# Moving the split point of the second layer's per-batch pipeline around the expert phase, and redistributing the mixture combine steps over the remaining turns

A Trainium2 kernel in raw Bass, reviewed for correctness before it was run.

## The reference

~~~python
import numpy as np
import jax
import jax.numpy as jnp
def _softmax(x, axis=-1):
    return jax.nn.softmax(x, axis=axis)
def _gelu(x):
    return jax.nn.gelu(x, approximate=True)
def _silu(x):
    return jax.nn.silu(x)
def _sigmoid(x):
    return jax.nn.sigmoid(x)
def _layernorm(x, axis=-1, eps=1e-05):
    m = jnp.mean(x, axis=axis, keepdims=True)
    v = jnp.var(x, axis=axis, keepdims=True)
    return (x - m) / jnp.sqrt(v + eps)
def _scatter_add(tgt, idx, src, axis=0):
    return tgt.at[idx].add(src)
def _segment_sum(src, seg, n):
    return jax.ops.segment_sum(src, seg, n)
kernel_name = 'mk_recurrent_d2_jaxref_r4_1934f0'
def setup_inputs(seed: int=0):
    np.random.seed(seed)
    _w = jnp.asarray
    def _L0_attn_setup():
        import jax, jax.numpy as jnp
        import numpy as np
        B, T, D_IN, D_OUT, NH = (4, 512, 256, 256, 16)
        HD = D_OUT // NH
        SCALE = 1.0 / float(np.sqrt(HD))
        key = jax.random.key(seed)
        k1, k2, k3 = jax.random.split(key, 3)
        x = jax.random.normal(k1, (B, T, D_IN), dtype=jnp.float32)
        w_qkv = jax.random.normal(k2, (3 * D_OUT, D_IN), dtype=jnp.float32) / np.sqrt(D_IN)
        w_out = jax.random.normal(k3, (D_OUT, D_OUT), dtype=jnp.float32) / np.sqrt(D_OUT)
        return {'x': x, 'w_qkv': w_qkv, 'w_out': w_out}
    _L0_attn_in = _L0_attn_setup()
    def _L0_ffn_setup():
        import jax, jax.numpy as jnp
        import numpy as np
        DIM = 256
        HIDDEN = 768
        SCALE = 1.0 / 127.0
        def _dequant(w_int, dtype):
            return w_int.astype(dtype) * jnp.asarray(SCALE, dtype)
        key = jax.random.key(seed)
        k_x, k_g, k_u, k_d = jax.random.split(key, 4)
        x = jax.random.normal(k_x, (4, 512, DIM), dtype=jnp.float32)
        w_gate = jax.random.randint(k_g, (HIDDEN, DIM), -127, 128, dtype=jnp.int32)
        w_up = jax.random.randint(k_u, (HIDDEN, DIM), -127, 128, dtype=jnp.int32)
        w_down = jax.random.randint(k_d, (DIM, HIDDEN), -127, 128, dtype=jnp.int32)
        return {'x': x, 'w_gate': w_gate, 'w_up': w_up, 'w_down': w_down}
    _L0_ffn_in = _L0_ffn_setup()
    def _L1_attn_setup():
        import jax, jax.numpy as jnp
        import numpy as np
        from jax import lax
        D_MODEL = 256
        SEQ_LEN = 2048
        ORDER = 2
        BATCH = 2
        def _hyena_fwd(x, in_proj_w, in_proj_b, short_w, short_b, fw1, fb1, fw2, fb2, fw3, fb3, out_w, out_b):
            B, L, C = x.shape
            proj = (x @ in_proj_w + in_proj_b).reshape(B, L, C, ORDER + 1)
            v = proj[..., 0]
            x_branches = [proj[..., i] for i in range(1, ORDER + 1)]
            vc = v.transpose(0, 2, 1)
            vc = lax.conv_general_dilated(vc, short_w, window_strides=(1,), padding=((1, 1),), feature_group_count=C, dimension_numbers=('NCH', 'OIH', 'NCH'))
            v = (vc + short_b[None, :, None]).transpose(0, 2, 1)
            pos = jnp.linspace(0.0, 1.0, L, dtype=x.dtype)[:, None]
            h = jax.nn.gelu(pos @ fw1 + fb1, approximate=False)
            h = jax.nn.gelu(h @ fw2 + fb2, approximate=False)
            coefs = (h @ fw3 + fb3).reshape(L, C, ORDER)
            n = 2 * L
            v_fft = jnp.fft.rfft(v, n=n, axis=1)
            output = v
            for i in range(ORDER):
                h_fft = jnp.fft.rfft(coefs[:, :, i], n=n, axis=0)
                conv = jnp.fft.irfft(v_fft * h_fft[None], n=n, axis=1)[:, :L, :]
                output = x_branches[i] * conv
            return output @ out_w + out_b
        key = jax.random.key(seed)
        ks = jax.random.split(key, 16)
        s = 0.02
        return {'x': jax.random.normal(ks[0], (BATCH, SEQ_LEN, D_MODEL), jnp.float32), 'in_proj_w': jax.random.normal(ks[1], (D_MODEL, D_MODEL * (ORDER + 1)), jnp.float32) * s, 'in_proj_b': jax.random.normal(ks[2], (D_MODEL * (ORDER + 1),), jnp.float32) * s, 'short_w': jax.random.normal(ks[3], (D_MODEL, 1, 3), jnp.float32) * 0.5, 'short_b': jax.random.normal(ks[4], (D_MODEL,), jnp.float32) * s, 'fw1': jax.random.normal(ks[5], (1, 64), jnp.float32) * 0.5, 'fb1': jax.random.normal(ks[6], (64,), jnp.float32) * s, 'fw2': jax.random.normal(ks[7], (64, 128), jnp.float32) * 0.1, 'fb2': jax.random.normal(ks[8], (128,), jnp.float32) * s, 'fw3': jax.random.normal(ks[9], (128, D_MODEL * ORDER), jnp.float32) * 0.05, 'fb3': jax.random.normal(ks[10], (D_MODEL * ORDER,), jnp.float32) * s, 'out_w': jax.random.normal(ks[11], (D_MODEL, D_MODEL), jnp.float32) * s, 'out_b': jax.random.normal(ks[12], (D_MODEL,), jnp.float32) * s}
    _L1_attn_in = _L1_attn_setup()
    def _L1_ffn_setup():
        import jax, jax.numpy as jnp
        import numpy as np
        B, S, D, DO = (4, 512, 256, 256)
        E, K = (20, 2)
        key = jax.random.key(seed)
        ks = jax.random.split(key, 6)
        sc_d = 1.0 / np.sqrt(D)
        sc_h = 1.0 / np.sqrt(D // 4)
        return {'x': jax.random.normal(ks[0], (B, S, D), jnp.float32), 'wg1': jax.random.normal(ks[1], (D, D // 4), jnp.float32) * sc_d, 'bg1': jnp.zeros((D // 4,), jnp.float32), 'wg2': jax.random.normal(ks[2], (D // 4, 2 * E), jnp.float32) * sc_h, 'bg2': jnp.zeros((2 * E,), jnp.float32), 'We': jax.random.normal(ks[3], (E, D, DO), jnp.float32) * sc_d, 'be': jnp.zeros((E, DO), jnp.float32)}
    _L1_ffn_in = _L1_ffn_setup()
    _d = {'L0_attn_x': _L0_attn_in['x'], 'L0_attn_w_qkv': _L0_attn_in['w_qkv'], 'L0_attn_w_out': _L0_attn_in['w_out'], 'L0_ffn_w_gate': _L0_ffn_in['w_gate'], 'L0_ffn_w_up': _L0_ffn_in['w_up'], 'L0_ffn_w_down': _L0_ffn_in['w_down'], 'L1_attn_in_proj_w': _L1_attn_in['in_proj_w'], 'L1_attn_in_proj_b': _L1_attn_in['in_proj_b'], 'L1_attn_short_w': _L1_attn_in['short_w'], 'L1_attn_short_b': _L1_attn_in['short_b'], 'L1_attn_fw1': _L1_attn_in['fw1'], 'L1_attn_fb1': _L1_attn_in['fb1'], 'L1_attn_fw2': _L1_attn_in['fw2'], 'L1_attn_fb2': _L1_attn_in['fb2'], 'L1_attn_fw3': _L1_attn_in['fw3'], 'L1_attn_fb3': _L1_attn_in['fb3'], 'L1_attn_out_w': _L1_attn_in['out_w'], 'L1_attn_out_b': _L1_attn_in['out_b'], 'L1_ffn_wg1': _L1_ffn_in['wg1'], 'L1_ffn_bg1': _L1_ffn_in['bg1'], 'L1_ffn_wg2': _L1_ffn_in['wg2'], 'L1_ffn_bg2': _L1_ffn_in['bg2'], 'L1_ffn_We': _L1_ffn_in['We'], 'L1_ffn_be': _L1_ffn_in['be']}
    _x0 = _d['L0_attn_x']
    _d['L0_attn_x'] = jax.random.normal(jax.random.fold_in(jax.random.key(seed), 1), (8, 512, 256), dtype=_x0.dtype)
    del _x0
    return _d
def reference(L0_attn_x, L0_attn_w_qkv, L0_attn_w_out, L0_ffn_w_gate, L0_ffn_w_up, L0_ffn_w_down, L1_attn_in_proj_w, L1_attn_in_proj_b, L1_attn_short_w, L1_attn_short_b, L1_attn_fw1, L1_attn_fb1, L1_attn_fw2, L1_attn_fb2, L1_attn_fw3, L1_attn_fb3, L1_attn_out_w, L1_attn_out_b, L1_ffn_wg1, L1_ffn_bg1, L1_ffn_wg2, L1_ffn_bg2, L1_ffn_We, L1_ffn_be):
    def _L0_attn_ref(x, w_qkv, w_out):
        import jax, jax.numpy as jnp
        import numpy as np
        B, T, D_IN, D_OUT, NH = (4, 512, 256, 256, 16)
        HD = D_OUT // NH
        SCALE = 1.0 / float(np.sqrt(HD))
        b, t, _ = x.shape
        qkv = jnp.einsum('btd,ed->bte', x, w_qkv)
        qkv = qkv.reshape(b, t, 3, NH, HD)
        q, k, v = jnp.moveaxis(qkv, 2, 0)
        scores = jnp.einsum('bqhd,bkhd->bhqk', q, k) * SCALE
        causal_bias = (1.0 - jnp.tril(jnp.ones((t, t), dtype=x.dtype))) * -10000.0
        scores = scores + causal_bias
        attn = jax.nn.softmax(scores, axis=-1)
        out = jnp.einsum('bhqk,bkhd->bqhd', attn, v)
        out = out.reshape(b, t, D_OUT)
        return jnp.einsum('btd,ed->bte', out, w_out)
    def _L0_ffn_ref(x, w_gate, w_up, w_down):
        import jax, jax.numpy as jnp
        import numpy as np
        DIM = 256
        HIDDEN = 768
        SCALE = 1.0 / 127.0
        def _dequant(w_int, dtype):
            return w_int.astype(dtype) * jnp.asarray(SCALE, dtype)
        wg = _dequant(w_gate, x.dtype)
        wu = _dequant(w_up, x.dtype)
        wd = _dequant(w_down, x.dtype)
        gate = jnp.einsum('bsd,hd->bsh', x, wg)
        up = jnp.einsum('bsd,hd->bsh', x, wu)
        h = jax.nn.silu(gate) * up
        return jnp.einsum('bsh,dh->bsd', h, wd)
    def _L1_attn_ref(x, in_proj_w, in_proj_b, short_w, short_b, fw1, fb1, fw2, fb2, fw3, fb3, out_w, out_b):
        import jax, jax.numpy as jnp
        import numpy as np
        from jax import lax
        D_MODEL = 256
        SEQ_LEN = 2048
        ORDER = 2
        BATCH = 2
        def _hyena_fwd(x, in_proj_w, in_proj_b, short_w, short_b, fw1, fb1, fw2, fb2, fw3, fb3, out_w, out_b):
            B, L, C = x.shape
            proj = (x @ in_proj_w + in_proj_b).reshape(B, L, C, ORDER + 1)
            v = proj[..., 0]
            x_branches = [proj[..., i] for i in range(1, ORDER + 1)]
            vc = v.transpose(0, 2, 1)
            vc = lax.conv_general_dilated(vc, short_w, window_strides=(1,), padding=((1, 1),), feature_group_count=C, dimension_numbers=('NCH', 'OIH', 'NCH'))
            v = (vc + short_b[None, :, None]).transpose(0, 2, 1)
            pos = jnp.linspace(0.0, 1.0, L, dtype=x.dtype)[:, None]
            h = jax.nn.gelu(pos @ fw1 + fb1, approximate=False)
            h = jax.nn.gelu(h @ fw2 + fb2, approximate=False)
            coefs = (h @ fw3 + fb3).reshape(L, C, ORDER)
            n = 2 * L
            v_fft = jnp.fft.rfft(v, n=n, axis=1)
            output = v
            for i in range(ORDER):
                h_fft = jnp.fft.rfft(coefs[:, :, i], n=n, axis=0)
                conv = jnp.fft.irfft(v_fft * h_fft[None], n=n, axis=1)[:, :L, :]
                output = x_branches[i] * conv
            return output @ out_w + out_b
        return _hyena_fwd(x, in_proj_w, in_proj_b, short_w, short_b, fw1, fb1, fw2, fb2, fw3, fb3, out_w, out_b)
    def _L1_ffn_ref(x, wg1, bg1, wg2, bg2, We, be):
        import jax, jax.numpy as jnp
        import numpy as np
        B, S, D, DO = (4, 512, 256, 256)
        E, K = (20, 2)
        Bv, Sv, Dv = x.shape
        xf = x.reshape(-1, Dv)
        h = jax.nn.gelu(xf @ wg1 + bg1, approximate=False)
        logits = (xf @ 0.0 + (h @ wg2 + bg2))[:, :E] if False else (h @ wg2 + bg2)[:, :E]
        probs = jax.nn.softmax(logits, axis=-1)
        top_vals, top_idx = jax.lax.top_k(probs, K)
        N = xf.shape[0]
        gates = jnp.zeros((N, E), xf.dtype).at[jnp.arange(N)[:, None], top_idx].set(top_vals)
        def body(y, eb):
            We_e, be_e, g_e = eb
            return (y + g_e[:, None] * (xf @ We_e + be_e), None)
        y0 = jnp.zeros((N, be.shape[-1]), xf.dtype)
        y, _ = jax.lax.scan(body, y0, (We, be, gates.T))
        return y.reshape(Bv, Sv, -1)
    x = L0_attn_x
    xn = _layernorm(x, axis=-1)
    s = _L0_attn_ref(xn, L0_attn_w_qkv, L0_attn_w_out)
    g = _silu(_L0_ffn_ref(xn, L0_ffn_w_gate, L0_ffn_w_up, L0_ffn_w_down))
    x = x + s * g
    xn = _layernorm(x, axis=-1)
    s = _L1_attn_ref(xn, L1_attn_in_proj_w, L1_attn_in_proj_b, L1_attn_short_w, L1_attn_short_b, L1_attn_fw1, L1_attn_fb1, L1_attn_fw2, L1_attn_fb2, L1_attn_fw3, L1_attn_fb3, L1_attn_out_w, L1_attn_out_b)
    g = _silu(_L1_ffn_ref(xn, L1_ffn_wg1, L1_ffn_bg1, L1_ffn_wg2, L1_ffn_bg2, L1_ffn_We, L1_ffn_be))
    x = x + s * g
    return x
_drawn_inputs = setup_inputs
def setup_inputs(seed=0):
    import zlib
    import numpy as np
    out = dict(_drawn_inputs(seed))
    spreads = {'L1_ffn_bg1': (0.0, 0.1), 'L1_ffn_bg2': (0.0, 0.1), 'L1_ffn_be': (0.0, 0.1)}
    factors = {}
    for name, (base, spread) in spreads.items():
        noise = np.random.default_rng([zlib.crc32(name.encode()), seed]).standard_normal(out[name].shape)
        drawn = base * np.exp(spread * noise) if base else spread * noise
        out[name] = jnp.asarray(drawn.astype(out[name].dtype))
    for name, factor in factors.items():
        out[name] = (out[name] * factor).astype(out[name].dtype)
    return out
~~~

## The kernel before

This version passed the check below.

Parts that the change does not touch are left out, as marked.

~~~python
import math
import numpy as np
import concourse.bass as bass
from concourse import mybir
from contextlib import ExitStack
F32 = mybir.dt.float32
F32R = mybir.dt.float32r
F16 = mybir.dt.float16
I32 = mybir.dt.int32
U32 = mybir.dt.uint32
ALU = mybir.AluOpType
ACT = mybir.ActivationFunctionType
AX = mybir.AxisListType
P = 128
B, T, C = 8, 512, 256
NT = T // P
CC = C // P
NH, HD = 16, 16
NG, GH = 4, 4
SCALE = 1.0 / math.sqrt(HD)
FF = 768
NF = FF // P
QSCALE = 1.0 / 127.0
EPS = 1e-5
MASK = -10000.0 / SCALE
KS = 96
HG = 64
NE, TOPK = 20, 2
NBLK = B * T * TOPK // P + NE
CAP = B * T + P
NROWS = NE * CAP + NE * P
FQ = 512
NQ = FQ // P
HI, LO = 0, 1
EARLY = 3
FIRST_HALF = 3
ZW = 448
M0 = 64
PAIRS = ((HI, HI), (HI, LO), (LO, HI))
Q_PARTS, K_PARTS = zip(*PAIRS)
# ... lines 41 to 44 left out
def program(nc, x, wqkvT, woutT, wguT, wdT, wg1, bg1, wg2, bg2, winT, bin_, short, wo2, bo2, fw1, fb1, fw2, fb2,
            fw3, fb3, We, be, ident_c, ramp_c, pos_c, dft_c, idft_c, out):
    x1_rows = nc.dram_tensor("x1_rows", (B, T, C), F32, kind="Internal").ap()
    xn2T_parts = nc.dram_tensor("xn2T_parts", (B, P, 2, CC, T), F32, kind="Internal").ap()
    qk_parts = nc.dram_tensor("qk_parts", (2, 2, P, 2, T), F32, kind="Internal").ap()
    slots_in = nc.dram_tensor("slots_in", (NROWS, C), F32, kind="Internal").ap()
    slots_out = nc.dram_tensor("slots_out", (NBLK * P, C), F32, kind="Internal").ap()
    ctx = ExitStack()
    with ctx:
        sem = lambda name: ctx.enter_context(nc.semaphore(name))
        cursor = [-(-nc.sbuf_base // 32) * 32]
        def size(shape, dt):
            n = 2 if dt == F16 else 4
            for s in shape[1:]:
                n *= s
# ... lines 60 to 107 left out
        V = keep("V", [P, NT, NH, 2 * HD])
        G = keep("G", [P, NT, C])
# ... lines 110 to 143 left out
        PS = ctx.enter_context(nc.psum_tensor("PS", [P, 8, T], F32))
# ... lines 145 to 198 left out
        S = {n: sem("s_" + n) for n in names.split()}
        UNITS = ((3, (0, 1), 512), (3, (2, 3), 512), (2, (0, 1), 384), (2, (2, 3), 384),
                 (1, (0, 1, 2, 3), 256), (0, (0, 1, 2, 3), 128))
        NU = len(UNITS)
        BANK = (0, 2, 4, 6, 4, 6)
        PIECES = (((0, 0, 0),), ((1, 0, 512), (3, 384, 896)), ((2, 0, 1024),))
        WIDTH = (512, 512, 256)
        COL = {0: 0, 1: 512, 2: 1024, 3: 896}
        def slot_of(g, u):
            if g == 0:
                return 2 if u % 2 == 0 else 4
            return 2 * (((NU + 1) * g + u + 1) % 2)
        def scores_of_unit(slot, u):
# ... lines 212 to 222 left out
        STACKED = 16 * 7
        def up_to(b):
            return min(b, B) if isinstance(b, int) else b
        ROUTE_STEPS = 16
        def route_step(dve, b, n, ins, wait=True):
# ... lines 228 to 254 left out
        with nc.Block() as block:
# ... lines 256 to 327 left out
            def _(pe):
# ... lines 329 to 389 left out
                def down(b, first):
                    for t in range(NT):
# ... lines 392 to 398 left out
                        for i in range(NF):
                            if t == 0:
                                pe.wait_ge(S["h_hi"], NF * b + i + 1)
                                if i < NF - 1:
                                    pe.wait_ge(S["h_lo"], (NF - 1) * b + i + 1)
                                else:
                                    pe.wait_ge(S["h_lo_last"], b + 1)
                            for part in (HI, LO):
# ... lines 407 to 430 left out
                def counts(b, bank):
                    pe.wait_ge(S["cnt"], b + 1)
                    of = lambda t, n: cnt[:, t:t + n, :].rearrange("p t e -> p (t e)")
                    for t in range(NT):
                        pe.matmul(PS[:, bank, C + NE * t:C + NE * NT], ones16[:, :] if t else before[:, :], of(0, NT - t),
                                  start=t == 0, stop=t == NT - 1, skip_group_check=True)
                    for t in range(NT):
# ... lines 438 to 440 left out
                def unit(b, g, u):
# ... lines 442 to 454 left out
                    elif u == 1:
                        pe.wait_ge(S["mrow_sb"], NG * b + g)
                    else:
                        pe.wait_ge(S["maxed"], NU * (NG * b + g) + u - 1)
                    qt, heads, keys = UNITS[u]
                    places, _ = scores_of_unit(slot, u)
                    a_bank = 1 if keys > 256 else T // keys
                    for n, (j, out) in enumerate(zip(heads, places)):
                        hd = GH * g + j
# ... lines 464 to 546 left out
                def sequence(b, first=False, last=False):
# ... lines 548 to 554 left out
                    unit(b, 0, 1)
                    qk_tiles = iter(()) if last else iter(range(4))
                    for u in range(2, NU + 1):
                        if not last and u != 4:
# ... lines 559 to 588 left out
            def _(act):
# ... lines 590 to 593 left out
                def split_qk(b):
                    for m in range(4):
# ... lines 596 to 598 left out
                        act.wait_ge(S["qk_ps"], 4 * b + m + 1)
                        dst = khl if m % 2 else qhl
                        act.activation(dst[:, m // 2, HI, :], PS[:, m % 2, :], ACT.Copy).then_inc(S["qk_hi"], 1)
                def keep_v(b):
# ... lines 603 to 711 left out
            def _(dve):
                NORM_X = (xin, stats, mv, veps, rstd, xn, "ln_var", "ln_std", "ln_done")
                NORM_X1 = (xres, stats2, mv2, veps2, rstd2, xn2, "ln2_var", "ln2_std", "ln2_done")
                def norm_stats(b, norm):
                    src, st, _, _, _, _, var_sem, _, _ = norm
                    if norm is NORM_X:
                        dve.wait_ge(S["x_in"], 16 * (b + 1))
                    else:
                        dve.wait_ge(S["x1_sb"], b + 1)
                    for t in range(NT):
# ... lines 722 to 748 left out
                def split_qk(b, tiles):
                    for m in tiles:
                        dve.wait_ge(S["qk_hi"], 4 * b + m + 1)
                        dst = khl if m % 2 else qhl
                        dve.tensor_tensor(dst[:, m // 2, LO, :], PS[:, m % 2, :], f(dst[:, m // 2, HI, :]),
                                          ALU.subtract).then_inc(S["qk_lo"], 1)
# ... lines 755 to 991 left out
        HA = keep("HA", [P, 2, 2, C])
        HB = keep("HB", [P, 2, 2, C])
        HN = keep("HN", [P, 2, 2, C])
# ... lines 995 to 1003 left out
        Z = keep("Z", [P, 2, NQ, C])
# ... lines 1005 to 1038 left out
        U = {n: sem("u_" + n) for n in """xT_in edges vx_ps vx_sb conv0 conv tr v2_hi v2_lo vf_ps vf_sb
# ... lines 1040 to 1043 left out
        PLAN_STEPS = 21
# ... lines 1045 to 1060 left out
                                 (fb2c[:, :], fb2), (fw3s[:, :], fw3),
                                 (fb3b[:, :], fb3.partition_broadcast(P)),
                                 (st_f[:, :, :], dft_c.rearrange("(c p) n -> p c n", p=P))):
                    sp.dma_start(dst, src).then_inc(m_in, 16)
                for dst, src in ((st_i[:, :, :], idft_c.rearrange("(c p) n -> p c n", p=P)),
                                 (st_win[:, :, :], winT.rearrange("(c p) n -> p c n", p=P)),
                                 (Wo2[:, :, :], wo2.rearrange("(c p) n -> p c n", p=P)),
                                 (bo2b[:, :], bo2.partition_broadcast(P)), (binc[:, :], bin_),
                                 (shortc[:, :, :], short)):
                    sp.dma_start(dst, src).then_inc(t_in, 16)
                sp.dma_start(f(xT[:, :, :, :]), xn2T_parts[0]).then_inc(U["xT_in"], 16)
            @block.gpsimd
            def _(pool):
                pool.memset(ones[:, :], 1.0).then_inc(r_pool, 1)
                pool.memset(vt[:, :, 0:1], 0.0)
                pool.memset(vt[:, :, T + 1:T + 2], 0.0)
                pool.wait_ge(t_in, 16 * 6)
                for n, (w, src) in enumerate(((Inv, st_i), (Win, st_win))):
                    pool.wait_ge(t_hi, n + 2)
                    pool.tensor_tensor(w[:, LO, :, :], src[:, :, :], f(w[:, HI, :, :]), ALU.subtract)
            @block.scalar
            def _(act):
                act.wait_ge(m_in, 16 * 8)
                act.wait_ge(f_ps, 1)
                act.activation(h1s[:, :], PS[0:64, 4, :], ACT.Gelu, bias=fb1c[:, 0:1]).then_inc(f_sb, 1)
                act.activation(Fwd[:, HI, :, :], st_f[:, :, :], ACT.Copy).then_inc(t_hi, 1)
                act.wait_ge(f_ps, 2)
                act.activation(h2s[:, :], PS[:, 5, :], ACT.Gelu, bias=fb2c[:, 0:1]).then_inc(f_sb, 1)
                act.wait_ge(f_cf, 1)
                act.activation(v2[:, HI, :, :], Z[:, 0, :, :], ACT.Copy).then_inc(f_hi, 1)
                act.wait_ge(t_in, 16 * 6)
                for hi, src in ((Inv, st_i), (Win, st_win)):
                    act.activation(hi[:, HI, :, :], src[:, :, :], ACT.Copy).then_inc(t_hi, 1)
                for half in range(2):
                    act.wait_ge(f_ps, 4 + 2 * half)
                    act.activation(HA[:, half, :, :].rearrange("p a c -> p (a c)"), PS[:, 4 + 2 * half, :], ACT.Copy
                                   ).then_inc(h_sb, 1)
                    act.activation(HN[:, half, :, :].rearrange("p a c -> p (a c)"), PS[:, 4 + 2 * half, :], ACT.Copy
                                   ).then_inc(h_sb, 1)
                    act.wait_ge(f_ps, 5 + 2 * half)
                    act.activation(HB[:, half, :, :].rearrange("p a c -> p (a c)"), PS[:, 5 + 2 * half, :], ACT.Copy
                                   ).then_inc(h_sb, 1)
            @block.tensor
            def _(pe):
                pe.wait_ge(m_in, 16 * 8)
                pe.matmul(PS[0:64, 4, :], fw1s[:, :], posr[:, :], start=True, stop=True).then_inc(f_ps, 1)
                pe.wait_ge(f_sb, 1)
                pe.matmul(PS[:, 5, :], fw2s[:, :], h1s[:, :], start=True, stop=True).then_inc(f_ps, 1)
                pe.wait_ge(f_sb, 2)
                for t in range(NT):
                    last = pe.matmul(PS[:, 6 + t // 2, C * (t % 2):C * (t % 2) + C], h2s[:, P * t:P * t + P], fw3s[:, :],
                                     start=True, stop=True)
                last.then_inc(f_ps, 1)
                pe.wait_ge(f_lo, 1)
                transform(pe, v2, 4, f_ps)
                pe.wait_ge(r_pool, 1)
                pe.wait_ge(r_dve, PLAN_STEPS)
                for n in range(2):
                    last = pe.matmul(PS[:, 2, 128 * n:128 * n + NBLK], ones[:, :], spread[:, n, :], start=True, stop=True)
                last.then_inc(r_ps, 1)
            @block.vector
            def _(dve):
                made = [0]
                def step(ins):
                    made[0] += 1
                    ins.then_inc(r_dve, 1)
                    dve.wait_ge(r_dve, made[0])
                for part in range(2):
                    ranks(dve, B - 1, 0, part)
                dve.tensor_copy(last_row[:, :], next_row[:, :])
                step(dve.tensor_tensor(per[:, 3, :], next_row[:, :], first_row[:, :], ALU.subtract))
                step(dve.tensor_scalar(peri[:, 0, :], per[:, 3, :], float(P - 1), None, ALU.add))
                step(dve.tensor_scalar(peri[:, 1, :], peri[:, 0, :], 7, None, ALU.arith_shift_right))
                step(dve.tensor_copy(per[:, 0, :], peri[:, 1, :]))
                step(dve.tensor_copy(per[:, 1, :], per[:, 0, :]))
                a, z = 1, 2
                for d in (1, 2, 4, 8, 16):
                    dve.tensor_copy(per[:, z, 0:d], per[:, a, 0:d])
                    step(dve.tensor_tensor(per[:, z, d:NE], per[:, a, d:NE], per[:, a, 0:NE - d], ALU.add))
                    a, z = z, a
                step(dve.tensor_scalar(per[:, 4, :], per[:, a, :], tile_col[:, 0:1], None, ALU.is_le))
                step(dve.tensor_tensor(per[:, 5, :], per[:, 4, :], per[:, 0, :], ALU.mult))
                step(dve.tensor_reduce(out=col[:, 0:1], in_=per[:, 4, :], op=ALU.add, axis=AX.X))
                step(dve.tensor_reduce(out=col[:, 1:2], in_=per[:, 5, :], op=ALU.add, axis=AX.X))
                step(dve.tensor_tensor(col[:, 1:2], tile_col[:, 0:1], col[:, 1:2], ALU.subtract))
                step(dve.tensor_scalar(col[:, 1:2], col[:, 1:2], float(P), None, ALU.mult))
                step(dve.scalar_tensor_tensor(out=col[:, 1:2], in0=col[:, 0:1], scalar=float(CAP), in1=col[:, 1:2],
                                              op0=ALU.mult, op1=ALU.add))
                step(dve.tensor_tensor(per[:, 6, :], per[:, a, :], per[:, 0, :], ALU.subtract))
                step(dve.scalar_tensor_tensor(out=shift[:, :], in0=per[:, 6, :], scalar=-float(P), in1=first_row[:, :],
                                              op0=ALU.mult, op1=ALU.add))
                for n in range(2):
                    step(dve.tensor_scalar(spread[:, n, :], ident[:, 0:NBLK], col[:, n:n + 1], None, ALU.mult))
                assert made[0] == PLAN_STEPS
                dve.wait_ge(f_ps, 3)
                for n in range(2):
                    last = dve.tensor_tensor(Z[:, 0, 2 * n:2 * n + 2, :], PS[:, 6 + n, :].rearrange("p (t c) -> p t c", t=2),
                                             fb3b[:, :].unsqueeze(1).to_broadcast([P, 2, C]), ALU.add)
                last.then_inc(f_cf, 1)
                dve.wait_ge(t_hi, 1)
                dve.tensor_tensor(Fwd[:, LO, :, :], st_f[:, :, :], f(Fwd[:, HI, :, :]), ALU.subtract)
                dve.wait_ge(f_hi, 1)
                dve.tensor_tensor(v2[:, LO, :, :], Z[:, 0, :, :], f(v2[:, HI, :, :]), ALU.subtract).then_inc(f_lo, 1)
                dve.wait_ge(h_sb, 6)
                step(dve.tensor_copy(HN[0:1, :, 0, :], HB[0:1, :, 0, :]))
                dve.memset(HB[0:1, :, 0, :], 0.0)
                dve.wait_ge(r_ps, 1)
                dve.tensor_scalar(block_expert[:, :], PS[:, 2, 0:NBLK], float(NE - 1), None, ALU.min)
                dve.tensor_copy(block_row[:, :], PS[:, 2, 128:128 + NBLK])
        ND = 20
        MID = 1
        def x2_of(b, m):
            return s2[:, NT * b + 2 * m:NT * b + 2 * m + 2, :].rearrange("p t c -> p (t c)")
        def products(pe, out, lhs, rhs, chunks, stop=True):
            n, last = len(PAIRS) * chunks, None
            for c in range(chunks):
                for i, j in PAIRS:
                    n -= 1
                    last = pe.matmul(out, lhs(i, c), rhs(j, c), start=last is None, stop=stop and n == 0,
                                     skip_group_check=not stop)
            return last
        def project(pe, b):
            pe.wait_ge(U["xT_in"], 16 * (b + 1))
            at_least(pe, U["vf_sb"], 4 * b)
            for m in range(4):
                products(pe, PS[:, m, :], lambda i, c: Win[:, i, c, P * m:P * m + P],
                         lambda j, c: xT[:, j, c, :], CC).then_inc(U["vx_ps"], 1)
        def transposes(pe, b):
            pe.wait_ge(U["conv"], 4 * (b + 1))
            if b > 0:
                at_least(pe, U["s_sb"], 2 * (b - 1))
            for t in range(NT):
                for m in range(CC):
                    o = C * (t % 2) + P * m
                    last = pe.transpose(PS[:, 4 + t // 2, o:o + P], cv[:, 0, m, P * t:P * t + P], ident[:, :])
            last.then_inc(U["tr"], 1)
        def forward(pe, b):
            pe.wait_ge(U["v2_lo"], b + 1)
            pe.wait_ge(U["vx_sb"], 4 * (b + 1))
            transform(pe, v2, 0, U["vf_ps"])
        def back_whole(pe, b):
            pe.wait_ge(U["z_lo"], 2 * b + 1)
            at_least(pe, U["o_sb"], 2 * b)
            for m in range(CC):
                products(pe, PS[:, 6 + m, :], lambda i, c: Zs[:, i, 0, c, P * m:P * m + P],
                         lambda j, c: Inv[:, j, c, :], NQ, stop=False)
        def back_mixed(pe, b):
            pe.wait_ge(U["z_lo"], 2 * (b + 1))
            for m in range(CC):
                n = 0
                for c in range(NQ):
                    for i, j in PAIRS:
                        n += 1
                        last = pe.matmul(PS[:, 6 + m, T // 2:T], Zs[:, i, 1, c, P * m:P * m + P],
                                         Inv[:, j, c, 0:T // 2], start=False, stop=n == 3 * NQ,
                                         skip_group_check=True)
                last.then_inc(U["y_ps"], 1)
        def project_out(pe, b, last):
            pe.wait_ge(U["o_sb"], 2 * (b + 1))
            pe.wait_ge(U["v2_lo"], B if last else b + 2)
            if last:
                pe.wait_ge(U["s_sb"], 2 * b)
            for t in range(NT):
                for c in range(CC):
                    ins = pe.matmul(PS[:, 4 + t // 2, C * (t % 2):C * (t % 2) + C],
                                    o32[:, c, P * t:P * t + P], Wo2[:, c, :], start=c == 0, stop=c == CC - 1)
                if t % 2:
                    ins.then_inc(U["s_ps"], 1)
        def projected(act, b, tiles):
            for m in tiles:
                act.wait_ge(U["vx_ps"], 4 * b + m + 1)
                if m < 2:
                    at_least(act, U["conv"], 4 * b)
                dst = vt[:, m, 1:T + 1] if m < 2 else x2_of(b, m - 2)
                act.activation(dst, PS[:, m, :], ACT.Identity, bias=binc[:, m:m + 1]).then_inc(U["vx_sb"], 1)
        def first_tap(act, b):
            for m in range(CC):
                act.wait_ge(U["vx_sb"], 4 * b + m + 1)
                if m == 0:
                    at_least(act, U["tr"], b)
                    if b > MID:
                        act.wait_ge(U["edges"], 1)
                act.activation(cv[:, 0, m, :], vt[:, m, 0:T], ACT.Identity, scale=shortc[:, m, 0:1],
                               bias=shortc[:, m, 3:4]).then_inc(U["conv0"], 1)
        def split_v_high(act, b):
            act.wait_ge(U["tr"], b + 1)
            at_least(act, U["vf_ps"], 4 * b)
            act.activation(v2[:, HI, :, :].rearrange("p (a t) c -> p a (t c)", a=2), PS[:, 4:6, :], ACT.Copy
                           ).then_inc(U["v2_hi"], 1)
        def transformed(act, b):
            for n in range(4):
                act.wait_ge(U["vf_ps"], 4 * b + n + 1)
                if n == 0:
                    at_least(act, U["dstep"], ND * b)
                act.activation(Vf[:, n // 2, 2 * (n % 2):2 * (n % 2) + 2, :].rearrange("p q c -> p (q c)"),
                               PS[:, n, :], ACT.Copy).then_inc(U["vf_sb"], 1)
        def split_z_high(act, b, z):
            if z == 0:
                act.wait_ge(U["dstep"], ND * b + 6)
                at_least(act, U["y_ps"], 2 * b)
            else:
                act.wait_ge(U["dstep"], ND * (b + 1))
            act.activation(Zs[:, HI, z, :, :], Z[:, z, :, :], ACT.Copy).then_inc(U["z_hi"], 1)
        def short_filter(dve, b):
            for k in (1, 2):
                for m in range(CC):
                    if k == 1:
                        dve.wait_ge(U["conv0"], 2 * b + m + 1)
                        at_least(dve, U["tr"], b)
                    else:
                        dve.wait_ge(U["conv"], 4 * b + m + 1)
                    if k == 2:
                        dve.wait_ge(U["vx_sb"], 4 * b + 2)
                        if b > MID:
                            dve.wait_ge(U["edges"], 1)
                    dve.scalar_tensor_tensor(out=cv[:, 2 - k, m, :], in0=vt[:, m, k:k + T],
                                             scalar=shortc[:, m, k:k + 1],
                                             in1=cv[:, k - 1, m, :], op0=ALU.mult, op1=ALU.add
                                             ).then_inc(U["conv"], 1)
        def split_v_low(dve, b):
            dve.wait_ge(U["v2_hi"], b + 1)
# ... lines 1282 to 1353 left out
        RING, HALF = 6, 3
# ... lines 1355 to 1360 left out
        NI = NBLK // RING
# ... lines 1362 to 1391 left out
        with nc.Block() as block:
            @block.sync
            def _(sp):
# ... lines 1395 to 1400 left out
                sp.wait_ge(S["sent"], 128 * B)
                sp.wait_ge(U["dstep"], ND * MID)
                for u in range(RING):
                    load_block(sp, u)
                sp.wait_ge(U["conv"], 4 * (MID + 1))
                sp.wait_ge(U["tr"], MID + 1)
                sp.dma_start(bes[:, :], be.partition_broadcast(P)).then_inc(b_in, 16)
            @block.tensor
            def _(pe):
                project(pe, 0)
                transposes(pe, 0)
                forward(pe, 0)
                for b in range(MID):
                    pe_turn(pe, b)
            @block.scalar
            def _(act):
# ... lines 1417 to 1421 left out
                transformed(act, 0)
                for b in range(MID):
                    split_z_high(act, b, 0)
                    projected(act, b + 1, (0, 1))
# ... lines 1426 to 1429 left out
                    next_rows_T(act, b + 2)
                    split_v_high(act, b + 1)
                    transformed(act, b + 1)
            @block.vector
            def _(dve):
                pos_in_blocks(dve)
                short_filter(dve, 0)
                split_v_low(dve, 0)
                for b in range(MID):
                    with_filter(dve, b)
                    if b > 0:
                        branch_out(dve, b - 1)
                    short_filter(dve, b + 1)
                    split_z_low(dve, b, 1)
                    split_v_low(dve, b + 1)
                    gated(dve, b)
                branch_out(dve, MID - 1)
            @block.gpsimd
            def _(pool):
                pool.wait_ge(S["ranked"], B)
                pool.wait_ge(S["ln2_done"], NT * B)
                pool.tensor_tensor(idle_q[:, 2:3], ramp_col[:, :], ramp_col[:, :], ALU.mult)
                for t in range(NT):
                    for k in range(TOPK):
                        send(pool, t, k)
        W = {n: sem("e_" + n + "_of") for n in "tr xT out kept".split()}
        def in_turns(eng, before, turn):
            before()
            for i in range(NI):
                turn(i, last=i == NI - 1)
        with nc.Block() as block:
            @block.sync
            def _(sp):
                def turn(i, last=False):
                    for u in range(RING):
                        if not last:
                            sp.wait_ge(W["tr"], RING * i + u + 1)
                            load_block(sp, RING * (i + 1) + u)
                        if u % HALF == HALF - 1:
                            h_ = u // HALF
                            sp.wait_ge(W["kept"], RING * i + u + 1)
                            sp.dma_start(half_rows(slots_out, 2 * i + h_), yb[:, HALF * h_:HALF * h_ + HALF, :]
                                         ).then_inc(yb_out[h_], 16)
                in_turns(sp, lambda: None, turn)
                for h_ in range(2):
                    sp.wait_ge(yb_out[h_], 16 * NI)
            @block.tensor
            def _(pe):
                def transposes(i, u):
                    if u % HALF == 0:
                        pe.wait_ge(xb_in[u // HALF % 2], 16 * HALF * (i + u // RING + 1))
                    at_least(pe, W["xT"], RING * i + u - HALF + 1)
                    for c in range(CC):
                        last = pe.transpose(PS[:, u % HALF, P * c:P * c + P], xb[:, u % RING, P * c:P * c + P],
                                            ident[:, :])
                    last.then_inc(W["tr"], 1)
                def expert_of(block):
                    return pe.value_load(block_expert[0:1, bass.ds(block, 1)], min_val=0, max_val=NE - 1)
                def turn(i, last=False):
                    nonlocal expert
                    for u in range(RING):
                        if not last or u + 2 < RING:
                            transposes(i, u + 2)
                        pe.wait_ge(W["xT"], RING * i + u + 1)
                        at_least(pe, W["kept"], RING * i + u - HALF + 1)
                        for c in range(CC):
                            ins = pe.matmul(PS[:, HALF + u % HALF, 0:C], xbT[:, u, c, :],
                                            Wes[:, bass.ds(expert, 1), c, :].rearrange("p o n -> p (o n)"),
                                            start=c == 0, stop=c == CC - 1)
                            if c == 0 and not (last and u + 1 == RING):
                                following = expert_of(RING * i + u + 1)
                        ins.then_inc(W["out"], 1)
                        expert = following
                def before():
                    transposes(0, 0)
                    transposes(0, 1)
                    pe.wait_ge(w_e, 16 * CC * NE // 4)
                expert = expert_of(0)
                in_turns(pe, before, turn)
            @block.scalar
            def _(act):
                def turn(i, last=False):
                    for u in range(RING):
                        act.wait_ge(W["tr"], RING * i + u + 1)
                        at_least(act, W["out"], RING * (i - 1) + u + 1)
                        act.activation(xbT[:, u, :, :].rearrange("p c k -> p (c k)"), PS[:, u % HALF, 0:C],
                                       ACT.Copy).then_inc(W["xT"], 1)
                in_turns(act, lambda: None, turn)
            @block.vector
            def _(dve):
                def turn(i, last=False):
                    for u in range(RING):
                        expert = dve.value_load(block_expert[0:1, bass.ds(RING * i + u, 1)], min_val=0, max_val=NE - 1)
                        dve.wait_ge(W["out"], RING * i + u + 1)
                        if u % HALF == 0:
                            at_least(dve, yb_out[u // HALF], 16 * i)
                        dve.tensor_tensor(yb[:, u, :], PS[:, HALF + u % HALF, 0:C], bes[:, bass.ds(expert * C, C)],
                                          ALU.add).then_inc(W["kept"], 1)
                def before():
                    dve.wait_ge(b_in, 16)
                in_turns(dve, before, turn)
        cursor[0] = wes_at
        yg = keep("yg", [P, 2, TOPK, NT, C])
        acc = keep("acc", [P, 2, NT, C])
        sg = keep("sg", [P, 2, NT, C])
        x1b = keep("x1b", [P, 2, NT, C])
        assert cursor[0] <= nc.sbuf_usable_end
        X = {n: sem("x_" + n) for n in "idle prem acc_sb sg_sb prod out_sb".split()}
        for n in ("x1_in", "got", "stored"):
            X[n] = [sem(f"x_{n}{e}") for e in range(2)]
        combined = {b: [b - 1] + ([B - 1] if b == B - 1 else []) for b in range(MID, B)}
        def load_x1(sp, n):
            sp.dma_start(x1b[:, n % 2, :, :], x1_rows[n].rearrange("(t p) d -> p t d", p=P)
                         ).then_inc(X["x1_in"][n % 2], 16)
        def gate(n, t, k):
            return gates[:, NT * n + t, k:k + 1]
        def first_choice(act, n):
            act.wait_ge(X["got"][n % 2], 128 * (n // 2 + 1))
            at_least(act, X["out_sb"], n - 1)
            for t in range(NT):
                last = act.activation(acc[:, n % 2, t, :], yg[:, n % 2, 0, t, :], ACT.Identity, scale=gate(n, t, 0))
            last.then_inc(X["prem"], 1)
        def silu_of_mixture(act, n):
            act.wait_ge(X["acc_sb"], n + 1)
            at_least(act, X["stored"][n % 2], 16 * (n // 2))
            act.activation(sg[:, n % 2, :, :], acc[:, n % 2, :, :], ACT.Silu).then_inc(X["sg_sb"], 1)
        def second_choice(dve, n):
            dve.wait_ge(X["prem"], n + 1)
            dve.wait_ge(X["got"][n % 2], 128 * (n // 2 + 1))
            for t in range(NT):
                last = dve.scalar_tensor_tensor(out=acc[:, n % 2, t, :], in0=yg[:, n % 2, 1, t, :],
                                                scalar=gate(n, t, 1), in1=acc[:, n % 2, t, :],
                                                op0=ALU.mult, op1=ALU.add)
            last.then_inc(X["acc_sb"], 1)
        def result_rows(dve, n):
            dve.wait_ge(X["sg_sb"], n + 1)
            dve.wait_ge(U["s_sb"], 2 * (n + 1))
            dve.tensor_tensor(acc[:, n % 2, :, :], sg[:, n % 2, :, :], s2[:, NT * n:NT * n + NT, :], ALU.mult
                              ).then_inc(X["prod"], 1)
            dve.wait_ge(X["prod"], n + 1)
            dve.wait_ge(X["x1_in"][n % 2], 16 * (n // 2 + 1))
            dve.tensor_tensor(sg[:, n % 2, :, :], acc[:, n % 2, :, :], x1b[:, n % 2, :, :], ALU.add
                              ).then_inc(X["out_sb"], 1)
        with nc.Block() as block:
            @block.sync
            def _(sp):
                load_x1(sp, 0)
                load_x1(sp, 1)
                for n in range(B):
                    sp.wait_ge(X["out_sb"], n + 1)
                    sp.dma_start(out[n].rearrange("(t p) d -> p t d", p=P), sg[:, n % 2, :, :]
                                 ).then_inc(X["stored"][n % 2], 16)
                    if n + 2 < B:
                        load_x1(sp, n + 2)
                for e in range(2):
                    sp.wait_ge(X["stored"][e], 16 * B // 2)
            @block.tensor
            def _(pe):
                for b in range(MID, B):
                    pe_turn(pe, b)
            @block.scalar
            def _(act):
                for b in range(MID, B):
                    last = b == B - 1
                    split_z_high(act, b, 0)
                    for n in combined[b][0:1]:
                        first_choice(act, n)
                    if not last:
                        projected(act, b + 1, (0, 1))
                        first_tap(act, b + 1)
                        projected(act, b + 1, (2,))
                    split_z_high(act, b, 1)
                    for n in combined[b][0:1]:
                        silu_of_mixture(act, n)
                    for n in combined[b][1:2]:
                        first_choice(act, n)
                    if not last:
                        projected(act, b + 1, (3,))
                        if b + 2 < B:
                            next_rows_T(act, b + 2)
                        split_v_high(act, b + 1)
                    for n in combined[b][1:2]:
                        silu_of_mixture(act, n)
                    if not last:
                        transformed(act, b + 1)
            @block.vector
            def _(dve):
                for b in range(MID, B):
                    last = b == B - 1
                    with_filter(dve, b)
                    for n in combined[b][0:1]:
                        second_choice(dve, n)
                    if b > MID:
                        branch_out(dve, b - 1)
                    if not last:
                        short_filter(dve, b + 1)
                    split_z_low(dve, b, 1)
                    for n in combined[b][0:1]:
                        result_rows(dve, n)
                    if not last:
                        split_v_low(dve, b + 1)
                    for n in combined[b][1:2]:
                        second_choice(dve, n)
                    gated(dve, b)
                    if last:
                        branch_out(dve, b)
                    for n in combined[b][1:2]:
                        result_rows(dve, n)
            @block.gpsimd
            def _(pool):
                pool.memset(vt[:, :, 0:1], 0.0)
                pool.memset(vt[:, :, T + 1:T + 2], 0.0).then_inc(U["edges"], 1)
                for n in range(B):
                    at_least(pool, X["acc_sb"], n - 1)
                    at_least(pool, X["idle"], n)
                    pool.tensor_tensor(idle_q[:, 3:4], ramp_col[:, :], ramp_col[:, :], ALU.mult
                                       ).then_inc(X["idle"], 1)
                    for k in range(TOPK):
                        for t in range(NT):
                            pool.indirect_dma_start(yg[:, n % 2, k, t, :], None, slots_out,
                                                    bass.IndirectOffsetOnAxis(pos[:, n, t, k:k + 1], axis=0)
# ... lines 1651 to 1666 left out
def kernel(**inputs):
# ... lines 1668 to 1693 left out
    args = {name: nc.dram_tensor(name, v.shape, mybir.dt.from_np(v.dtype), kind="ExternalInput").ap()
            for name, v in arrays.items()}
    args["out"] = nc.dram_tensor("out", (B, T, C), F32, kind="ExternalOutput").ap()
# ... lines 1697 to 1699 left out
~~~

## The change

The Hyena pipeline over eight batches is cut by the expert phase. `MID` now places two full turns before that phase instead of one, so more convolution work runs while routed rows are being scattered. The final phase then has six turns for eight mixture combines, so `combined` is written out as a table. Turn 3 takes batches 1 and 2, and turn 7 still takes 6 and 7.

~~~diff
--- before.py
+++ after.py
@@ -1167,9 +1167,9 @@
                 dve.wait_ge(r_ps, 1)
                 dve.tensor_scalar(block_expert[:, :], PS[:, 2, 0:NBLK], float(NE - 1), None, ALU.min)
                 dve.tensor_copy(block_row[:, :], PS[:, 2, 128:128 + NBLK])
         ND = 20
-        MID = 1
+        MID = 2
         def x2_of(b, m):
             return s2[:, NT * b + 2 * m:NT * b + 2 * m + 2, :].rearrange("p t c -> p (t c)")
         def products(pe, out, lhs, rhs, chunks, stop=True):
             n, last = len(PAIRS) * chunks, None
@@ -1536,9 +1536,9 @@
         assert cursor[0] <= nc.sbuf_usable_end
         X = {n: sem("x_" + n) for n in "idle prem acc_sb sg_sb prod out_sb".split()}
         for n in ("x1_in", "got", "stored"):
             X[n] = [sem(f"x_{n}{e}") for e in range(2)]
-        combined = {b: [b - 1] + ([B - 1] if b == B - 1 else []) for b in range(MID, B)}
+        combined = {2: [0], 3: [1, 2], 4: [3], 5: [4], 6: [5], 7: [6, 7]}
         def load_x1(sp, n):
             sp.dma_start(x1b[:, n % 2, :, :], x1_rows[n].rearrange("(t p) d -> p t d", p=P)
                          ).then_inc(X["x1_in"][n % 2], 16)
         def gate(n, t, k):
~~~

## The check

The check is the build for the chip, then a run in the instruction-level simulator with its race detector on. The run must end, and the outputs must be finite and agree with the reference within bounds. The ways it can end:

A. it passes
B. a data race: two accesses to the same memory (SBUF, PSUM or DRAM) that nothing orders, a PSUM bank conflict among them
C. a semaphore race: a wait that different increments can meet, or an increment or clear that is not ordered with a wait and can change what the wait sees
D. deadlock or hang: instructions wait on each other for ever, whether the build finds the cycle, the simulator stops, or the run times out
E. NaN or inf turns up in an output or on the way
F. wrong values: finite, but they differ from the reference by more than the check allows
G. a read of memory that was never written or still holds another tile's data, or an access out of bounds
H. the build refuses the kernel: no space, an operand or instruction that the hardware rules do not allow, or a check of the builder such as low-precision accumulation
I. the chip stops the program with an error

## The review, before the run

**Combine table.** The final loops run `for b in range(MID, B)`, b = 2..7. The keys are 2..7 and the values cover 0..7 once, in ascending order. `first_choice`, `second_choice`, `silu_of_mixture` and `result_rows` therefore still run in n order on their engines, so cumulative waits such as `X["prem"], n + 1` keep their meaning.

**Two combines in a turn that is not last (b = 3).** This pairing is new, because turn 7 skips the `if not last` work.
- ScalarE: `first_choice(1)`, `silu(1)`, `first_choice(2)`, `projected(4,(3,))`, `split_v_high(4)`, `silu(2)`, `transformed(4)`.
- VectorE: `second_choice(1)`, `branch_out(2)`, `short_filter(4)`, `split_z_low(3,1)`, `result_rows(1)`, `split_v_low(4)`, `second_choice(2)`, `gated(3)`, `result_rows(2)`.
- `silu(2)` needs acc_sb 3 from `second_choice(2)`. That sits behind `split_v_low(4)`, which needs `split_v_high(4)`, issued earlier on ScalarE. `second_choice(2)` needs prem 3, also issued earlier. None of them needs `transformed(4)`, so there is no cycle.
- `result_rows(2)` needs s_sb 6. `branch_out(2)` runs in this same turn because `b > MID` holds (3 > 2).

**Buffers of parity 0 at n = 2.**
- `acc[0]`: `first_choice(2)` waits out_sb 1, set by `result_rows(0)` in turn 2.
- `yg[0]`: the gather for n = 2 waits acc_sb 1. `second_choice(0)` follows `first_choice(0)` through prem, so both readers are done.
- `got[0]` reaches 256 after two groups of eight DMAs at 16 each. The second group starts only after the first was waited for.
- `sg[0]`: `silu(2)` waits stored[0] 16.
- `x1b[0]`: `load_x1(2)` follows out_sb 1, and `result_rows(2)` waits x1_in[0] 32.

**n = 3 in turn 4.** It needs out_sb 2 and acc_sb 2, both produced in turn 3. The later turns match the old schedule.

**s_sb across the split.** Before the experts, VectorE runs `branch_out(0)` in turn 1 and `branch_out(1)` after the loop, so s_sb = 4. `result_rows(0)` and `result_rows(1)` need 2 and 4. `transposes(3)` in the first PE turn of the final block needs 4. Turn 2 skips `branch_out(1)`, so it is not run twice.

**The extra turn before the experts.** `if b > 0: branch_out(dve, b - 1)` now runs for the first time, in the same position as in the final block. `transposes(2)` needs s_sb 2 and conv 12. `branch_out(0)` precedes `short_filter(2)` on VectorE and needs only `project_out(0)` from PE turn 0. `project_out(1)` needs o_sb 4 and v2_lo 3, supplied by `gated(1)` and `split_v_low(2)`.

**Overlaid memory.** Ring loads wait `ND * MID` = 40 dsteps. The bias load waits conv 12 and tr 3, which are the last `short_filter` and `transposes` of that block. All three thresholds scale with `MID`. The stages still running afterwards are of the same kinds as before.

**vt edges.** Batches 0..2 use the early memset, still intact because the bias load waits conv 12. Batch 3 onward satisfies `b > MID` and waits `edges`.

**Input rows.** `next_rows_T(act, b + 2)` loads batches 2 and 3 before the experts, and the final block continues with 4. xT carries one pending batch across the expert phase, as before.

**PSUM.** The expert phase uses banks 0–5. `transformed(2)` and `branch_out(1)` have drained their banks before the block ends, and `gated(1)` has drained 6–7.

**Shapes, space and numerics.** No allocation depends on `MID` or the table. Arithmetic and accumulation order are unchanged.

**Least trust.** Turn b = 3, where a second combine runs beside full pipeline work. Next is the hidden body of `pe_turn`, which must keep `project_out(b)` in turn b. The trailing `branch_out(dve, MID - 1)` already required that with the old split.

Chances: A 91%, B 3%, C 1%, D 2.5%, E 0.3%, F 1%, G 0.7%, H 0.4%, I 0.1%.
Forecast: A.

## The result

The version passed the check. It also gave the right result on a Trainium2 chip.

## An earlier try

An earlier version of this change deadlocked:

~~~text
DeadlockException: Deadlock detected!
simulate(): machine quiescent with 7 timeline(s) still parked — deadlock:
  core 0 I-11063: parked on SemWait { wait: SyncWait { sync_type: semaphore, id: 220, ant_name: Some("x_out_sb"), wait_mode: sem_ge_imm, wait_value: Some(1), wait_reg: None }, receive_overhead_ns: 0 }
  core 0 I-11141: parked on SemWait { wait: SyncWait { sync_type: semaphore, id: 180, ant_name: Some("u_conv"), wait_mode: sem_ge_imm, wait_value: Some(16), wait_reg: None }, receive_overhead_ns: 12 }
  core 0 I-11912: parked on SemWait { wait: SyncWait { sync_type: semaphore, id: 217, ant_name: Some("x_acc_sb"), wait_mode: sem_ge_imm, wait_value: Some(2), wait_reg: None }, receive_overhead_ns: 8 }
  core 0 I-11914: parked on DeviceAcquire { device: Engine { engine: Activation, component: WAIT_STAGE }, role: OTHER, parts: DeviceParts { mask: 65535, mode: 0 } }
  core 0 I-11915: parked on DeviceAcquire { device: Engine { engine: Activation, component: WAIT_STAGE }, role: OTHER, parts: DeviceParts { mask: 65535, mode: 0 } }
[cut]
~~~

From that version to this one:

~~~diff
--- before.py
+++ after.py
@@ -1531,19 +1531,19 @@
         cursor[0] = wes_at
         yg = keep("yg", [P, 2, TOPK, NT, C])
         acc = keep("acc", [P, 2, NT, C])
         sg = keep("sg", [P, 2, NT, C])
         x1b = keep("x1b", [P, 2, NT, C])
         assert cursor[0] <= nc.sbuf_usable_end
         X = {n: sem("x_" + n) for n in "idle prem acc_sb sg_sb prod out_sb".split()}
         for n in ("x1_in", "got", "stored"):
             X[n] = [sem(f"x_{n}{e}") for e in range(2)]
-        combined = {b: [b - 1] + ([B - 1] if b == B - 1 else []) for b in range(MID, B)}
+        combined = {2: [0], 3: [1, 2], 4: [3], 5: [4], 6: [5], 7: [6, 7]}
         def load_x1(sp, n):
             sp.dma_start(x1b[:, n % 2, :, :], x1_rows[n].rearrange("(t p) d -> p t d", p=P)
                          ).then_inc(X["x1_in"][n % 2], 16)
         def gate(n, t, k):
             return gates[:, NT * n + t, k:k + 1]
         def first_choice(act, n):
             act.wait_ge(X["got"][n % 2], 128 * (n // 2 + 1))
             at_least(act, X["out_sb"], n - 1)
             for t in range(NT):
~~~

## Which parts matter

Each of these was run through the same check:

- the change without its part at lines 1540 to 1540 (from `combined = {b: [b - 1] + ([B - 1] if b == B - 1 else []) for b in rang`) of the kernel before: deadlocked ("DeadlockException: Deadlock detected! / simulate(): machine quiescent with 7 timeline(s) still parked — deadlock: /   core 0 I-11063: parked on SemWait { wait: SyncWait { sync_type: semaphore, id: 220, ant_name: Some("x_out_sb"), wait_mode: sem_ge_imm, wait_value: Some(1), wait_reg: None }, receive_overhead_ns: 0 }")

## Why

**What decides the outcome.** Eight mixture combines, n = 0..7, must each run once and in rising order, because every handover between the engines is a cumulative count. `first_choice` adds one to `prem`, and `second_choice(n)` waits `dve.wait_ge(X["prem"], n + 1)`. `second_choice` adds one to `acc_sb`, and `silu_of_mixture(n)` waits `act.wait_ge(X["acc_sb"], n + 1)`. The table `{2: [0], 3: [1, 2], 4: [3], 5: [4], 6: [5], 7: [6, 7]}` keeps this over the six turns left by `MID = 2`.

**The slip that was run.** The earlier try kept the old formula, `combined = {b: [b - 1] + ...  for b in range(MID, B)}`. With `MID = 1` it gives 0..7. With `MID = 2` it starts at `{2: [1], ...}`, so n = 0 is never combined. The run of the change without its table is that same version, and it deadlocked in the same way.

In turn 2 of that version, the code orders are these:
- ScalarE: `first_choice(1)`, two calls of `projected(3, ...)` with `first_tap(3)` between them, `split_z_high(2, 1)`, `silu_of_mixture(1)`. The next `first_choice` comes only in turn 3, after that silu.
- VectorE: `with_filter(2)`, `second_choice(1)`, and only later `short_filter(3)`.

`second_choice(1)` needs `prem` 2, but `first_choice(1)` has made only 1. `silu_of_mixture(1)` needs `acc_sb` 2, and `acc_sb` is still 0. VectorE therefore waits for a ScalarE instruction that stands behind ScalarE's own wait on VectorE.

The printed waits fit. `x_acc_sb` 2 is the silu of n = 1. `u_conv` 16 is `transposes(3)`, whose `short_filter(3)` stands behind the stuck `second_choice(1)`. `x_out_sb` 1 is the store of n = 0. VectorE's own line is not among the five printed of seven, so its wait on `prem` is read from the code.

**Turn 3, two combines beside full pipeline work.** ScalarE issues `first_choice(2)` and `split_v_high(4)` before `silu_of_mixture(2)`. VectorE's `split_v_low(4)` and `second_choice(2)` therefore have what they need from ScalarE, and the silu gets `acc_sb` 3. `result_rows(2)` waits `s_sb` 6, supplied by `branch_out(2)` earlier in the same turn.

**Reuse by parity.** `first_choice(2)` writes `acc[0]` after `out_sb` 1, which `result_rows(0)` gave in turn 2. The gather of n = 2 into `yg[0]` waits for `acc_sb` 1, after both readers of n = 0. `silu_of_mixture(2)` writes `sg[0]` after `stored[0]` reaches 16. `load_x1(2)` follows `out_sb` 1.

**Other slips, read from the code, not run.**
- A turn of the final phase that is not last cannot take n = b. `result_rows(b)` would wait for `s_sb` 2(b + 1), and for these b `branch_out(b)` runs only in turn b + 1 on the same engine.
- A turn cannot take three. The slices `[0:1]` and `[1:2]` would drop the third without a message, and the store loop would then wait for an `out_sb` count that never comes.

**The split itself.** The thresholds `ND * MID`, `4 * (MID + 1)`, `MID + 1` and `b > MID` move with `MID`. `branch_out(dve, MID - 1)` before the experts brings `s_sb` to 4, and turn 2 skips it because `b > MID` is false.

**Not settled.** The bodies of `pe_turn`, `with_filter`, `gated`, `branch_out` and `at_least` and the buffer overlay are left out above; the pass covers them, but their ordering cannot be read here. Other tables with `MID = 2`, and any gain in speed, are not shown.

## On a chip

This version also gave the right result on a Trainium2 chip, but nothing shown says how many runs that was or how far timing varied. The gathers put eight DMAs on one semaphore; the Trainium skill, "DMA: Bandwidth & Descriptors", says that an intermediate count does not tell which bytes have landed, and the code answers this by waiting for the whole 128 per group and holding the next group of that parity back by `acc_sb`.

## The review in hindsight

The forecast was right. The deciding step was the first one: "The keys are 2..7 and the values cover 0..7 once, in ascending order", joined to the remark that cumulative waits such as `X["prem"], n + 1` keep their meaning. That is exactly the property whose loss deadlocked the earlier try.

The trace of turn 3 dealt with the danger of a cycle between ScalarE and VectorE there by listing both engines' code orders and showing that `first_choice(2)` and `split_v_high(4)` precede `silu(2)`. Naming turn 3 as the place of least trust was sound.

One real gap is that the review did not evaluate the old formula at `MID = 2`. Doing so gives `{2: [1], ...}`, shows that n = 0 is lost, and explains why the table is part of the change rather than a choice of balance.

The statement that the early `vt` memset is "still intact because the bias load waits conv 12" assumes an overlay that the visible code only suggests. The pass does not contradict it.

## What to carry to other kernels

When a phase split moves, evaluate every schedule derived from it at the new value and check that each work item appears exactly once and in the order the cumulative semaphore counts expect. Here, a formula that dropped item 0 left `prem` one short of what `second_choice(1)` waits for and deadlocked the kernel. When a turn takes a second item, write out each engine's code order for that turn and check that what the other engine needs stands before the wait on it.
